# Per-slot completion semaphores for the weight-preparation DMAs (down and up pair stores, raw attention weight loads) in a raw Bass macaron block

A Trainium2 kernel in raw Bass, reviewed for correctness before it was run.

## The reference

~~~python
import numpy as np
import jax
import jax.numpy as jnp
def _softmax(x, axis=-1):
    return jax.nn.softmax(x, axis=axis)
def _gelu(x):
    return jax.nn.gelu(x, approximate=True)
def _silu(x):
    return jax.nn.silu(x)
def _sigmoid(x):
    return jax.nn.sigmoid(x)
def _layernorm(x, axis=-1, eps=1e-05):
    m = jnp.mean(x, axis=axis, keepdims=True)
    v = jnp.var(x, axis=axis, keepdims=True)
    return (x - m) / jnp.sqrt(v + eps)
def _scatter_add(tgt, idx, src, axis=0):
    return tgt.at[idx].add(src)
def _segment_sum(src, seg, n):
    return jax.ops.segment_sum(src, seg, n)
kernel_name = 'mk_macaron_d1_jaxref_r4_000b4e'
def setup_inputs(seed: int=0):
    np.random.seed(seed)
    _w = jnp.asarray
    def _L0_attn_setup():
        import jax, jax.numpy as jnp
        import numpy as np
        B, S, HIDDEN, H = (4, 1024, 512, 16)
        HD = HIDDEN // H
        def apply_rope(x, inv_freq):
            seq_len = x.shape[1]
            t = jnp.arange(seq_len, dtype=jnp.float32)[:, None]
            angle = t * inv_freq[None, :]
            sin = jnp.sin(angle)[None, :, None, :]
            cos = jnp.cos(angle)[None, :, None, :]
            x1, x2 = (x[..., ::2], x[..., 1::2])
            return jnp.concatenate([x1 * cos - x2 * sin, x1 * sin + x2 * cos], axis=-1)
        key = jax.random.key(seed)
        ks = jax.random.split(key, 5)
        x = jax.random.normal(ks[0], (B, S, HIDDEN), dtype=jnp.float32)
        scale = 1.0 / np.sqrt(HIDDEN)
        wq = jax.random.normal(ks[1], (HIDDEN, HIDDEN), dtype=jnp.float32) * scale
        wk = jax.random.normal(ks[2], (HIDDEN, HIDDEN), dtype=jnp.float32) * scale
        wv = jax.random.normal(ks[3], (HIDDEN, HIDDEN), dtype=jnp.float32) * scale
        wo = jax.random.normal(ks[4], (HIDDEN, HIDDEN), dtype=jnp.float32) * scale
        inv_freq = (1.0 / 10000.0 ** (np.arange(0, HD, 2, dtype=np.float32) / HD)).astype(np.float32)
        inv_freq = jnp.asarray(inv_freq)
        return {'x': x, 'wq': wq, 'wk': wk, 'wv': wv, 'wo': wo, 'inv_freq': inv_freq}
    _L0_attn_in = _L0_attn_setup()
    def _L0_ffn_setup():
        import jax, jax.numpy as jnp
        import numpy as np
        B, S, D, H = (4, 512, 512, 2048)
        def fwht(x):
            orig_shape = x.shape
            n = orig_shape[-1]
            x = x.reshape(-1, n)
            h = 1
            while h < n:
                xb = x.reshape(-1, n // (2 * h), 2, h)
                a = xb[:, :, 0, :]
                b = xb[:, :, 1, :]
                x = jnp.stack([a + b, a - b], axis=2).reshape(-1, n)
                h *= 2
            scale = jnp.asarray(1.0 / np.sqrt(n), dtype=x.dtype)
            return (x * scale).reshape(orig_shape)
        key = jax.random.key(seed)
        kx, k1, k2, k3 = jax.random.split(key, 4)
        x = jax.random.normal(kx, (B, S, D), dtype=jnp.float32)
        W1 = jax.random.normal(k1, (H, D), dtype=jnp.float32) * (1.0 / np.sqrt(D))
        W2 = jax.random.normal(k2, (D, H), dtype=jnp.float32) * (1.0 / np.sqrt(H))
        W3 = jax.random.normal(k3, (H, D), dtype=jnp.float32) * (1.0 / np.sqrt(D))
        return {'x': x, 'W1': W1, 'W2': W2, 'W3': W3}
    _L0_ffn_in = _L0_ffn_setup()
    _d = {'L0_attn_x': _L0_attn_in['x'], 'L0_attn_wq': _L0_attn_in['wq'], 'L0_attn_wk': _L0_attn_in['wk'], 'L0_attn_wv': _L0_attn_in['wv'], 'L0_attn_wo': _L0_attn_in['wo'], 'L0_attn_inv_freq': _L0_attn_in['inv_freq'], 'L0_ffn_W1': _L0_ffn_in['W1'], 'L0_ffn_W2': _L0_ffn_in['W2'], 'L0_ffn_W3': _L0_ffn_in['W3']}
    _x0 = _d['L0_attn_x']
    _d['L0_attn_x'] = jax.random.normal(jax.random.fold_in(jax.random.key(seed), 1), (4, 1024, 512), dtype=_x0.dtype)
    del _x0
    return _d
def reference(L0_attn_x, L0_attn_wq, L0_attn_wk, L0_attn_wv, L0_attn_wo, L0_attn_inv_freq, L0_ffn_W1, L0_ffn_W2, L0_ffn_W3):
    def _L0_attn_ref(x, wq, wk, wv, wo, inv_freq):
        import jax, jax.numpy as jnp
        import numpy as np
        B, S, HIDDEN, H = (4, 1024, 512, 16)
        HD = HIDDEN // H
        def apply_rope(x, inv_freq):
            seq_len = x.shape[1]
            t = jnp.arange(seq_len, dtype=jnp.float32)[:, None]
            angle = t * inv_freq[None, :]
            sin = jnp.sin(angle)[None, :, None, :]
            cos = jnp.cos(angle)[None, :, None, :]
            x1, x2 = (x[..., ::2], x[..., 1::2])
            return jnp.concatenate([x1 * cos - x2 * sin, x1 * sin + x2 * cos], axis=-1)
        b, s, _ = x.shape
        q = (x @ wq.T).reshape(b, s, H, HD)
        k = (x @ wk.T).reshape(b, s, H, HD)
        v = (x @ wv.T).reshape(b, s, H, HD)
        q = apply_rope(q, inv_freq)
        k = apply_rope(k, inv_freq)
        scores = jnp.einsum('bshd,bstd->bsht', q, k) / jnp.sqrt(jnp.float32(HD))
        weights = jax.nn.softmax(scores, axis=-1)
        attn = jnp.einsum('bsht,bstd->bshd', weights, v)
        attn = attn.reshape(b, s, HIDDEN)
        return attn @ wo.T
    def _L0_ffn_ref(x, W1, W2, W3):
        import jax, jax.numpy as jnp
        import numpy as np
        B, S, D, H = (4, 512, 512, 2048)
        def fwht(x):
            orig_shape = x.shape
            n = orig_shape[-1]
            x = x.reshape(-1, n)
            h = 1
            while h < n:
                xb = x.reshape(-1, n // (2 * h), 2, h)
                a = xb[:, :, 0, :]
                b = xb[:, :, 1, :]
                x = jnp.stack([a + b, a - b], axis=2).reshape(-1, n)
                h *= 2
            scale = jnp.asarray(1.0 / np.sqrt(n), dtype=x.dtype)
            return (x * scale).reshape(orig_shape)
        up_gate = jnp.einsum('bsd,hd->bsh', x, W1)
        up_lin = jnp.einsum('bsd,hd->bsh', x, W3)
        hidden = jax.nn.silu(up_gate) * up_lin
        hidden = fwht(hidden)
        out = jnp.einsum('bsh,dh->bsd', hidden, W2)
        return out
    x = L0_attn_x
    x = x + 0.5 * _L0_ffn_ref(_layernorm(x, axis=-1), L0_ffn_W1, L0_ffn_W2, L0_ffn_W3)
    x = x + _L0_attn_ref(_layernorm(x, axis=-1), L0_attn_wq, L0_attn_wk, L0_attn_wv, L0_attn_wo, L0_attn_inv_freq)
    x = x + 0.5 * _L0_ffn_ref(_layernorm(x, axis=-1), L0_ffn_W1, L0_ffn_W2, L0_ffn_W3)
    return x
_drawn_inputs = setup_inputs
def setup_inputs(seed=0):
    import zlib
    import numpy as np
    out = dict(_drawn_inputs(seed))
    spreads = {}
    factors = {}
    for name, (base, spread) in spreads.items():
        noise = np.random.default_rng([zlib.crc32(name.encode()), seed]).standard_normal(out[name].shape)
        drawn = base * np.exp(spread * noise) if base else spread * noise
        out[name] = jnp.asarray(drawn.astype(out[name].dtype))
    for name, factor in factors.items():
        out[name] = (out[name] * factor).astype(out[name].dtype)
    return out
~~~

## The kernel before

This version failed with a semaphore race:

~~~text
SemaphoreRace: Activation (I-2528) waits for semaphore $111 s_down_stored >= 16, which can be met by SP (I-61) (incremented it to 16) and also by SP (I-64) (incremented it to 32): on hardware the wait may pass after either.
~~~

~~~python
from contextlib import ExitStack
import numpy as np
import concourse.bass as bass
from concourse import mybir
FP32 = mybir.dt.float32
FP32R = mybir.dt.float32r
ALU = mybir.AluOpType
ACT = mybir.ActivationFunctionType
AX = mybir.AxisListType
B, S, D, HID = 4, 1024, 512, 2048
HEADS = 16
HD = D // HEADS
NF = HD // 2
P = 128
TOK = 512
TILES = B * S // TOK
SUBS = TOK // P
KT = D // P
HT = HID // P
POS = S // P
EPS = 1e-5
DOWN_SCALE = 0.5 / float(np.sqrt(HID))
SCORE_SCALE = 1.0 / float(np.sqrt(HD))
Q, K, V, O = range(4)
ADDS_TILE = 4
class Count:
    def __init__(self, sem):
        self.sem, self.start, self.k = sem, 0, 0
    def mark(self, ins):
        ins.then_inc(self.sem, 1)
        self.k += 1
        return self.start + self.k
def wide(ap, dim, n):
    shape = list(ap.shape)
    shape[dim] = n
    return ap.broadcast_to(shape)
def build(nc, x, up_raw, w2t, attn_raw, inv_freq, hadamard, identity, out):
    ctx = ExitStack()
    with ctx:
        def sb(name, shape, dt=FP32):
            return ctx.enter_context(nc.sbuf_tensor(name, shape, dt))
        def sem(name):
            return ctx.enter_context(nc.semaphore(name))
        up_pairs = nc.dram_tensor("up_pairs", [HT, P, 2 * 2 * KT * P], FP32).ap()
        down_pairs = nc.dram_tensor("down_pairs", [HT, P, 2 * D], FP32).ap()
        w_attn = sb("w_attn", [P, 4, 2, KT, D], FP32R)
        w_up = sb("w_up", [P, 2, 2, 2, KT, P], FP32R)
        w_down = sb("w_down", [P, 2, 2, D], FP32R)
        xt = [sb(f"xt{i}", [P, 2, KT, TOK], FP32R) for i in range(2)]
        hid = sb("hid", [P, 2, 2, TOK], FP32R)
        gated = sb("gated", [P, 2, TOK])
        x_in = sb("x_in", [P, SUBS, D])
        x_mid = sb("x_mid", [P, SUBS, D])
        x_out = sb("x_out", [P, SUBS, D])
        tok = sb("tok", [P, 4 * SUBS, D])
        prod = sb("prod", [P, 2, 2 * HEADS * HD])
        scores = sb("scores", [P, HEADS, HEADS])
        head_max = sb("head_max", [P, HEADS])
        head_sum = sb("head_sum", [P, HEADS])
        cos_t = sb("cos_t", [P, TILES * SUBS, NF])
        sin_t = sb("sin_t", [P, TILES * SUBS, NF])
        ident = sb("ident", [P, P])
        hada = sb("hada", [P, P])
        freq = sb("freq", [P, NF])
        stats = sb("stats", [P, SUBS, 6])
        mean_var = sb("mean_var", [P, SUBS, 2])
        rstd = sb("rstd", [P, SUBS])
        eps = sb("eps", [P, SUBS])
        mixed = sb("mixed", [P, HEADS, HD])
        carrier = sb("carrier", [P, 2])
        minus_half = sb("minus_half", [P, SUBS])
        acc = ctx.enter_context(nc.psum_tensor("acc", [P, SUBS, TOK], FP32))
        gu = ctx.enter_context(nc.psum_tensor("gu", [P, 4, TOK], FP32))
        s_const = sem("s_const")
        s_w2 = sem("s_w2")
        s_x = sem("s_x")
        s_attn_raw = sem("s_attn_raw")
        s_up_raw = [sem(f"s_up_raw{i}") for i in range(2)]
        s_up_loaded = [sem(f"s_up_loaded{i}") for i in range(2)]
        s_down_loaded = [sem(f"s_down_loaded{i}") for i in range(2)]
        s_up_stored = sem("s_up_stored")
        s_down_stored = sem("s_down_stored")
        s_out_stored = sem("s_out_stored")
        s_tabs = sem("s_tabs")
        s_trig = sem("s_trig")
        s_angle = sem("s_angle")
        s_fwht = sem("s_fwht")
        s_had_ps = sem("s_had_ps")
        s_down_hi = sem("s_down_hi")
        s_down_lo = sem("s_down_lo")
        s_up_hi = sem("s_up_hi")
        s_up_lo = sem("s_up_lo")
        s_wattn = sem("s_wattn")
        s_up_done = sem("s_up_done")
        s_silu = sem("s_silu")
        s_h = sem("s_h")
        s_hid_hi = sem("s_hid_hi")
        s_hid_lo = sem("s_hid_lo")
        s_down_done = sem("s_down_done")
        s_added = sem("s_added")
        s_var = sem("s_var")
        s_eps = sem("s_eps")
        s_rstd = sem("s_rstd")
        s_ln = sem("s_ln")
        s_xt_ps = sem("s_xt_ps")
        s_xt_hi = sem("s_xt_hi")
        s_xt_lo = sem("s_xt_lo")
        s_wo = sem("s_wo")
        s_x2 = sem("s_x2")
        s_mid = sem("s_mid")
        s_qk = sem("s_qk")
        s_rope = sem("s_rope")
        s_v_ps = sem("s_v_ps")
        s_v = sem("s_v")
        s_shift = sem("s_shift")
        s_exp = sem("s_exp")
        s_attn = sem("s_attn")
        s_dve = sem("s_dve")
        s_pool = sem("s_pool")
        block = ctx.enter_context(nc.Block())
        LAST = TILES - 1
        x_v = x.rearrange("(i s p) d -> i p s d", p=P, s=SUBS)
        out_v = out.rearrange("(i s p) d -> i p s d", p=P, s=SUBS)
        @block.sync
        def _(sp):
            def up_slot(u):
                return w_up[:, u].rearrange("p a b c d -> p (a b c d)").bitcast(FP32)
            def down_slot(u):
                return w_down[:, u].rearrange("p a n -> p (a n)").bitcast(FP32)
            def slab(pairs, j):
                return pairs[bass.ds(j, 1)].rearrange("o p n -> p (o n)")
            sp.dma_start(tok[:], w2t.rearrange("a p n -> p a n")).then_inc(s_w2, 16)
            sp.dma_start(hada[:], hadamard).then_inc(s_const, 16)
            sp.dma_start(ident[:], identity).then_inc(s_const, 16)
            sp.dma_start(freq[:], wide(inv_freq.rearrange("(a f) -> a f", a=1), 0, P)).then_inc(s_const, 16)
            sp.dma_start(x_in[:], x_v[0]).then_inc(s_x, 16)
            for j in range(2):
                sp.dma_start(prod[:, j, :], up_raw[j]).then_inc(s_up_raw[j], 16)
            for a in range(HT):
                sp.wait_ge(s_down_hi, a + 1)
                sp.wait_ge(s_down_lo, a + 1)
                sp.dma_start(down_pairs[a], down_slot(a % 2)).then_inc(s_down_stored, 16)
            sp.wait_ge(s_down_stored, 16 * HT)
            for m in range(4):
                sp.dma_start(tok[:, 4 * m:4 * m + 4, :], attn_raw[m]).then_inc(s_attn_raw, 16)
            for j in range(2):
                sp.dma_start(down_slot(j), down_pairs[j]).then_inc(s_down_loaded[j], 16)
            with sp.Fori(0, HT // 2 - 1) as jj:
                for u in range(2):
                    sp.wait_ge(s_up_hi, 2 * jj + u + 1)
                    sp.wait_ge(s_up_lo, 2 * jj + u + 1)
                    sp.dma_start(slab(up_pairs, 2 * jj + u), up_slot(u)).then_inc(s_up_stored, 16)
                    sp.dma_start(prod[:, u, :],
                                 slab(up_raw, 2 * jj + u + 2)).then_inc(s_up_raw[u], 16)
                    sp.wait_ge(s_down_done, 2 * jj + u + 1)
                    sp.dma_start(down_slot(u), slab(down_pairs, 2 * jj + u + 2)).then_inc(s_down_loaded[u], 16)
            for u in range(2):
                j = HT - 2 + u
                sp.wait_ge(s_up_hi, j + 1)
                sp.wait_ge(s_up_lo, j + 1)
                sp.dma_start(up_pairs[j], up_slot(u)).then_inc(s_up_stored, 16)
            sp.wait_ge(s_up_stored, 16 * HT)
            def load_up(j, u):
                sp.dma_start(up_slot(u), slab(up_pairs, j)).then_inc(s_up_loaded[u], 16)
            def load_down(j, u):
                sp.dma_start(down_slot(u), slab(down_pairs, j)).then_inc(s_down_loaded[u], 16)
            def weights(b):
                with sp.Fori(0, HT // 2) as jj:
                    for u in range(2):
                        sp.wait_ge(s_up_done, HT * b + 2 * jj + u - 1)
                        load_up(2 * jj + u, u)
                        sp.wait_ge(s_down_done, HT * b + 2 * jj + u - 1)
                        load_down(2 * jj + u, u)
            sp.wait_ge(s_mid, 1)
            sp.dma_start(x_in[:], x_v[1]).then_inc(s_x, 16)
            def iteration(i, last):
                weights(2 * i - 1)
                if not last:
                    sp.wait_ge(s_mid, i + 1)
                    sp.dma_start(x_in[:].rearrange("p s d -> p s d"),
                                 x_v[bass.ds(i + 1, 1)].rearrange("o p s d -> p (o s) d")).then_inc(s_x, 16)
                weights(2 * i)
                sp.wait_ge(s_added, SUBS * (2 * i + 1))
                sp.dma_start(out_v[bass.ds(i - 1, 1)].rearrange("o p s d -> p (o s) d"), x_out[:]).then_inc(s_out_stored, 16)
            with sp.Fori(1, LAST) as i:
                iteration(i, False)
            iteration(LAST, True)
            weights(2 * TILES - 1)
            sp.wait_ge(s_added, SUBS * 2 * TILES)
            sp.dma_start(out_v[LAST], x_out[:]).then_inc(s_out_stored, 16)
            sp.wait_ge(s_out_stored, 16 * TILES)
        @block.tensor
        def _(pe):
            def products(o, w_hi, w_lo, m_hi, m_lo, first, last):
                nc.tensor.matmul(o, w_hi, m_hi, start=first, stop=False)
                nc.tensor.matmul(o, w_hi, m_lo, start=False, stop=False)
                return nc.tensor.matmul(o, w_lo, m_hi, start=False, stop=last)
            def up(n, u, X):
                for w in range(2):
                    for k in range(KT):
                        ins = products(gu[:, 2 * u + w, :], w_up[:, u, 0, w, k, :], w_up[:, u, 1, w, k, :],
                                       X[:, 0, k, :], X[:, 1, k, :], k == 0, k == KT - 1)
                ins.then_inc(s_up_done, 1)
            def down(n, u, first, last):
                pe.wait_ge(s_hid_lo, n + 1)
                for s in range(SUBS):
                    ins = products(acc[:, s, :], hid[:, u, 0, s * P:(s + 1) * P], hid[:, u, 1, s * P:(s + 1) * P],
                                   w_down[:, u, 0, :], w_down[:, u, 1, :], first, last)
                ins.then_inc(s_down_done, 1)
            def transposes(src, bank, ks):
                for k in ks:
                    for s in range(SUBS):
                        ins = nc.tensor.transpose(bank[:, k, s * P:(s + 1) * P], tok[:, src(s), k * P:(k + 1) * P], ident[:])
                    ins.then_inc(s_xt_ps, 1)
            def ffn(b, X, build, before_build=None, src=None, first_block=False):
                n0 = HT * b
                def slabs(j, jj, u, kind):
                    if kind == "up":
                        if first_block:
                            pe.wait_ge(s_up_hi, j + 1)
                            pe.wait_ge(s_up_lo, j + 1)
                        else:
                            pe.wait_ge(s_up_loaded[u], 16 * (HT // 2 * (b - 1) + jj + 1))
                    else:
                        pe.wait_ge(s_down_loaded[u], 16 * (HT // 2 * b + jj + 1))
                slabs(0, 0, 0, "up")
                up(n0, 0, X)
                slabs(1, 0, 1, "up")
                up(n0 + 1, 1, X)
                if not first_block:
                    pe.wait_ge(s_added, SUBS * b)
                else:
                    pe.wait_ge(s_down_lo, HT)
                    pe.wait_ge(s_down_hi, HT)
                slabs(0, 0, 0, "down")
                down(n0, 0, True, False)
                with pe.Fori(1, HT // 2) as jj:
                    for u in range(2):
                        slabs(2 * jj + u, jj, u, "up")
                        pe.wait_ge(s_h, n0 + 2 * jj + u - 1)
                        up(n0 + 2 * jj + u, u, X)
                        v = 1 - u
                        slabs(2 * jj + u - 1, jj - v, v, "down")
                        down(n0 + 2 * jj + u - 1, v, False, False)
                if build:
                    before_build()
                    pe.wait_ge(s_h, n0 + HT - 1)
                    transposes(src, gu, (0, 1))
                    pe.wait_ge(s_h, n0 + HT)
                    transposes(src, gu, (2, 3))
                slabs(HT - 1, HT // 2 - 1, 1, "down")
                down(n0 + HT - 1, 1, False, True)
            def project(m, o, X, s):
                for k in range(KT):
                    ins = products(o, X[:, 0, k, s * P:(s + 1) * P], X[:, 1, k, s * P:(s + 1) * P],
                                   w_attn[:, m, 0, k, :], w_attn[:, m, 1, k, :], k == 0, k == KT - 1)
                return ins
            def qkv(i, X, ln, build, first):
                pe.wait_ge(s_xt_lo, 4 * (build + 1))
                for s in range(SUBS):
                    if s < 2:
                        if not first:
                            pe.wait_ge(s_x2, SUBS * (i - 1) + 2 * s + 2)
                    else:
                        pe.wait_ge(s_rope, SUBS * i + s - 1)
                    for m in (Q, K):
                        ins = project(m, gu[:, 2 * (s % 2) + m, :], X, s)
                    ins.then_inc(s_qk, 1)
                    if s == 1 and not first:
                        pe.wait_ge(s_ln, ln + 1)
                        transposes(lambda t: 12 + t, acc, range(KT))
                for s in range(SUBS):
                    pe.wait_ge(s_rope, SUBS * i + s // 2 + 3)
                    project(V, gu[:, s, :], X, s).then_inc(s_v_ps, 1)
            pe.wait_ge(s_const, 48)
            pe.wait_ge(s_fwht, 1)
            for a in range(HT):
                if a >= 4:
                    pe.wait_ge(s_down_hi, a - 3)
                    pe.wait_ge(s_down_lo, a - 3)
                nc.tensor.matmul(acc[:, a % 4, :], hada[:], tok[:, a, :], start=True, stop=True).then_inc(s_had_ps, 1)
            pe.wait_ge(s_ln, 1)
            for k in range(KT):
                for s in range(SUBS):
                    ins = nc.tensor.transpose(gu[:, k, s * P:(s + 1) * P], x_mid[:, s, k * P:(k + 1) * P], ident[:])
                ins.then_inc(s_xt_ps, 1)
            pe.wait_ge(s_xt_lo, 4)
            ffn(0, xt[0], False, first_block=True)
            pe.wait_ge(s_ln, 2)
            transposes(lambda s: 12 + s, acc, range(KT))
            pe.wait_ge(s_wattn, 4)
            qkv(0, xt[0], None, 1, True)
            pe.wait_ge(s_ln, 3)
            pe.wait_ge(s_v, SUBS)
            transposes(lambda s: 12 + s, gu, range(KT))
            def wo(i, build):
                pe.wait_ge(s_xt_lo, 4 * (build + 1))
                for s in range(SUBS):
                    project(O, gu[:, s, :], xt[1], s).then_inc(s_wo, 1)
            def iteration(i, last):
                e, l = 3 + 4 * (i - 1), 3 + 3 * (i - 1)
                pe.wait_ge(s_xt_lo, 4 * e)
                ffn(2 * i - 1, xt[0], True, lambda: pe.wait_ge(s_attn, SUBS * i), lambda s: 2 * s)
                wo(i, e)
                pe.wait_ge(s_ln, l + 1)
                transposes(lambda s: 12 + s, acc, range(KT))
                qkv(i, xt[0], l + 1, e + 1, False)
                pe.wait_ge(s_xt_lo, 4 * (e + 3))
                pe.wait_ge(s_v, SUBS * (i + 1))
                ffn(2 * i, xt[1], not last, lambda: pe.wait_ge(s_ln, l + 3), lambda s: 12 + s)
            with pe.Fori(1, LAST) as i:
                iteration(i, False)
            iteration(LAST, True)
            e, l = 3 + 4 * LAST - 1, 3 + 3 * LAST - 1
            pe.wait_ge(s_attn, SUBS * TILES)
            pe.wait_ge(s_h, HT * (2 * TILES - 1))
            transposes(lambda s: 2 * s, gu, range(KT))
            wo(TILES, e)
            pe.wait_ge(s_ln, l + 1)
            pe.wait_ge(s_added, SUBS * (2 * TILES - 1))
            transposes(lambda s: 12 + s, acc, range(KT))
            pe.wait_ge(s_xt_lo, 4 * (e + 2))
            pe.wait_ge(s_x2, SUBS * TILES)
            ffn(2 * TILES - 1, xt[1], False)
        @block.scalar
        def _(act):
            def silu(n, u, wait):
                act.wait_ge(s_up_done, n + 1)
                if wait:
                    act.wait_ge(s_hid_lo, n - 1)
                nc.scalar.activation(gated[:, u, :], gu[:, 2 * u, :], ACT.Silu).then_inc(s_silu, 1)
            def hid_high(n, u, wait):
                act.wait_ge(s_h, n + 1)
                if wait:
                    act.wait_ge(s_down_done, n - 1)
                nc.scalar.activation(hid[:, u, 0, :], gated[:, u, :], ACT.Copy).then_inc(s_hid_hi, 1)
            def xt_high(X, bank, build):
                for k in range(KT):
                    act.wait_ge(s_xt_ps, 4 * build + k + 1)
                    nc.scalar.activation(X[:, 0, k, :], bank[:, k, :], ACT.Copy).then_inc(s_xt_hi, 1)
            def ffn(b, attention):
                n0 = HT * b
                if attention is None:
                    with act.Fori(0, HT // 2) as jj:
                        for u in range(2):
                            silu(n0 + 2 * jj + u, u, True)
                            hid_high(n0 + 2 * jj + u, u, True)
                else:
                    with act.Fori(0, 2) as h:
                        for j in range(HT // 2):
                            silu(n0 + 8 * h + j, j % 2, True)
                            hid_high(n0 + 8 * h + j, j % 2, True)
                            if j == HT // 4:
                                exp(attention + h)
            def exp(c):
                act.wait_ge(s_shift, c + 1)
                nc.scalar.activation(scores[:], scores[:], ACT.Exp, scale=SCORE_SCALE).then_inc(s_exp, 1)
            act.wait_ge(s_angle, 1)
            nc.scalar.activation(sin_t[:, 0:POS], sin_t[:, 0:POS], ACT.Sin).then_inc(s_trig, 1)
            nc.scalar.activation(cos_t[:, 0:POS], cos_t[:, 0:POS], ACT.Sin).then_inc(s_trig, 1)
            act.wait_ge(s_trig, 2)
            for r in range(1, B):
                nc.scalar.activation(sin_t[:, r * POS:(r + 1) * POS], sin_t[:, 0:POS], ACT.Copy).then_inc(s_trig, 1)
                nc.scalar.activation(cos_t[:, r * POS:(r + 1) * POS], cos_t[:, 0:POS], ACT.Copy).then_inc(s_trig, 1)
            for a in range(HT):
                act.wait_ge(s_had_ps, a + 1)
                if a >= 2:
                    act.wait_ge(s_down_stored, 16 * (a - 1))
                nc.scalar.activation(w_down[:, a % 2, 0, :], acc[:, a % 4, :], ACT.Copy, scale=DOWN_SCALE).then_inc(s_down_hi, 1)
            xt_high(xt[0], gu, 0)
            def up_high(n, jj, u, wait):
                act.wait_ge(s_up_raw[u], 16 * (jj + 1))
                if wait:
                    act.wait_ge(s_up_done, n - 1)
                    act.wait_ge(s_up_stored, 16 * (n - 1))
                nc.scalar.activation(w_up[:, u, 0].rearrange("p a b c -> p (a b c)"), prod[:, u, :], ACT.Copy).then_inc(s_up_hi, 1)
            up_high(0, 0, 0, False)
            up_high(1, 0, 1, False)
            for u in range(2):
                silu(u, u, False)
                hid_high(u, u, False)
            with act.Fori(1, HT // 2) as jj:
                for u in range(2):
                    up_high(2 * jj + u, jj, u, True)
                    silu(2 * jj + u, u, True)
                    hid_high(2 * jj + u, u, True)
            def move_x(i):
                act.wait_ge(s_added, SUBS * (2 * i) if not isinstance(i, int) or i > 0 else SUBS)
                act.wait_ge(s_ln, 3 + 3 * (i - 1) + 1 if not isinstance(i, int) or i > 0 else 2)
                if not isinstance(i, int) or i > 0:
                    act.wait_ge(s_x2, SUBS * i)
                nc.scalar.activation(x_mid[:], x_in[:], ACT.Copy).then_inc(s_mid, 1)
            def values(i):
                for s in range(SUBS):
                    act.wait_ge(s_v_ps, SUBS * i + s + 1)
                    nc.scalar.activation(tok[:, 8 + s, :], gu[:, s, :], ACT.Copy).then_inc(s_v, 1)
            xt_high(xt[0], acc, 1)
            move_x(0)
            values(0)
            xt_high(xt[0], gu, 2)
            for c in range(2):
                exp(c)
            def iteration(i, last):
                e = 3 + 4 * (i - 1)
                ffn(2 * i - 1, SUBS * (i - 1) + 2)
                xt_high(xt[1], gu, e)
                xt_high(xt[0], acc, e + 1)
                move_x(i)
                xt_high(xt[1], acc, e + 2)
                values(i)
                ffn(2 * i, SUBS * i)
                if not last:
                    xt_high(xt[0], gu, e + 3)
            with act.Fori(1, LAST) as i:
                iteration(i, False)
            iteration(LAST, True)
            for c in (SUBS * TILES - 2, SUBS * TILES - 1):
                exp(c)
            e = 3 + 4 * LAST - 1
            xt_high(xt[1], gu, e)
            xt_high(xt[1], acc, e + 1)
            ffn(2 * TILES - 1, None)
        @block.gpsimd
        def _(pool):
            nc.gpsimd.memset(minus_half[:], -0.5).then_inc(s_tabs, 1)
            nc.gpsimd.memset(eps[:], EPS).then_inc(s_tabs, 1)
            nc.gpsimd.iota(scores[:].rearrange("p a b -> p (a b)")[:, 0:POS], pattern=[[P, POS]], base=0,
                           channel_multiplier=1, allow_small_or_imprecise_dtypes=True).then_inc(s_tabs, 1)
            pool.wait_ge(s_tabs, 3)
            def inverse_root(l):
                pool.wait_ge(s_var, l + 1)
                nc.gpsimd.tensor_tensor(rstd[:], mean_var[:, :, 1], eps[:], ALU.add).then_inc(s_eps, 1)
                pool.wait_ge(s_eps, l + 1)
                nc.gpsimd.tensor_tensor(rstd[:], rstd[:], minus_half[:], ALU.pow).then_inc(s_rstd, 1)
            inverse_root(0)
            for m in range(4):
                pool.wait_ge(s_attn_raw, 16 * (m + 1))
                raw = tok[:, 4 * m:4 * m + 4, :]
                nc.gpsimd.tensor_copy(w_attn[:, m, 0], raw).then_inc(s_pool, 1)
                pool.wait_ge(s_pool, m + 1)
                nc.gpsimd.tensor_tensor(w_attn[:, m, 1], raw, w_attn[:, m, 0].bitcast(FP32), ALU.subtract).then_inc(s_wattn, 1)
            with pool.Fori(1, 3 + 3 * LAST) as l:
                inverse_root(l)
        @block.vector
        def _(dve):
            chain = Count(s_dve)
            def link(ins):
                dve.wait_ge(s_dve, chain.mark(ins))
            def carry(sem, value):
                dve.wait_ge(sem, value)
                nc.vector.tensor_copy(carrier[:, 1:2], carrier[:, 0:1])
            def h_and_low(n, u, wait, between, wait_dve=True):
                dve.wait_ge(s_silu, n + 1)
                nc.vector.tensor_tensor(gated[:, u, :], gated[:, u, :], gu[:, 2 * u + 1, :], ALU.mult).then_inc(s_h, 1)
                between()
                dve.wait_ge(s_hid_hi, n + 1)
                nc.vector.tensor_tensor(hid[:, u, 1, :], gated[:, u, :], hid[:, u, 0, :].bitcast(FP32), ALU.subtract)\
                    .then_inc(s_hid_lo, 1)
            def xt_low(X, bank, build):
                for k in range(KT):
                    dve.wait_ge(s_xt_hi, 4 * build + k + 1)
                    nc.vector.tensor_tensor(X[:, 1, k, :], bank[:, k, :], X[:, 0, k, :].bitcast(FP32), ALU.subtract)\
                        .then_inc(s_xt_lo, 1)
            def layer_norm(src, dst, l):
                for s in range(SUBS):
                    at = chain.mark(nc.vector.bn_stats(stats[:, s, :], src[:, s, :]))
                carry(s_dve, at)
                for s in range(SUBS):
                    ins = nc.vector.bn_aggr(mean_var[:, s, :], stats[:, s, :])
                ins.then_inc(s_var, 1)
                dve.wait_ge(s_rstd, l + 1)
                for s in range(SUBS):
                    ins = nc.vector.tensor_scalar(dst(s), src[:, s, :], mean_var[:, s, 0:1], rstd[:, s:s + 1],
                                                  ALU.subtract, ALU.mult)
                ins.then_inc(s_ln, 1)
            def add_sums(b, src, dst):
                dve.wait_ge(s_down_done, HT * (b + 1))
                for s in range(SUBS):
                    ins = nc.vector.tensor_tensor(dst[:, s, :], src[:, s, :], acc[:, s, :], ALU.add)
                    ins.then_inc(s_added, 1)
            def heads(ap):
                return ap.rearrange("p (h d) -> p h d", h=HEADS)
            def tok_at(slot):
                if isinstance(slot, int):
                    return heads(tok[:, slot, :])
                return tok[:, bass.ds(slot, 1), :].rearrange("p o (h d) -> p (o h) d", h=HEADS)
            def qk_piece(s, g, half):
                q, k = tok_at(2 * s), tok_at(2 * s + 1)
                o = prod[:, half, :].rearrange("p (h t d) -> p h t d", h=2, t=HEADS)
                return nc.vector.tensor_tensor(
                    o, wide(q[:, 2 * g:2 * g + 2, None, :], 2, HEADS), wide(k[:, None, :, :], 1, 2), ALU.mult)
            def pv_piece(s, g, half):
                v = tok_at(8 + s)
                o = prod[:, half, :].rearrange("p (h d t) -> p h d t", h=2, d=HD)
                return nc.vector.tensor_tensor(
                    o, wide(scores[:, 2 * g:2 * g + 2, None, :], 2, HD),
                    wide(v.rearrange("p t d -> p d t")[:, None, :, :], 1, 2), ALU.mult)
            def qk_sum(g, half):
                return nc.vector.tensor_reduce(scores[:, 2 * g:2 * g + 2, :],
                                               prod[:, half, :].rearrange("p (h t d) -> p h t d", h=2, t=HEADS), AX.X, ALU.add)
            def pv_sum(s, g, half):
                return nc.vector.tensor_reduce(mixed[:, 2 * g:2 * g + 2, :],
                                               prod[:, half, :].rearrange("p (h d t) -> p h d t", h=2, d=HD), AX.X, ALU.add)
            def shift(last_sum, c):
                dve.wait_ge(s_dve, last_sum)
                link(nc.vector.tensor_reduce(head_max[:], scores[:], AX.X, ALU.max))
                nc.vector.tensor_tensor(scores[:], scores[:], wide(head_max[:, :, None], 2, HEADS), ALU.subtract)\
                    .then_inc(s_shift, 1)
            def row_sums(c):
                dve.wait_ge(s_exp, c + 1)
                link(nc.vector.tensor_reduce(head_sum[:], scores[:], AX.X, ALU.add))
                chain.mark(nc.vector.reciprocal(head_sum[:], head_sum[:]))
            PIECES = HEADS // 2
            CHAIN_SUB = 4 * PIECES + 3
            def attention_sub(s, c, step):
                for j in range(HT // 2):
                    g = 2 * (j % 4)
                    at = []
                    piece = qk_piece if j < 4 else pv_piece
                    def first():
                        at.append(chain.mark(piece(s, g, 0)))
                    if j == HT // 4:
                        step(j, lambda: None)
                        row_sums(c)
                        first()
                    else:
                        step(j, first)
                    at.append(chain.mark(piece(s, g + 1, 1)))
                    for half in range(2):
                        dve.wait_ge(s_dve, at[half])
                        done = chain.mark(qk_sum(g + half, half) if j < 4 else pv_sum(s, g + half, half))
                    if j == HT // 4 - 1:
                        shift(done, c)
                    if j == HT // 2 - 1:
                        dve.wait_ge(s_dve, done)
                        nc.vector.tensor_tensor(tok_at(2 * s), mixed[:], wide(head_sum[:, :, None], 2, HD),
                                                ALU.mult).then_inc(s_attn, 1)
            def ffn(b, subs, c):
                n0 = HT * b
                if subs is None:
                    with dve.Fori(0, HT // 2) as jj:
                        for u in range(2):
                            h_and_low(n0 + 2 * jj + u, u, True, lambda: None)
                    return
                start = chain.start + chain.k
                with dve.Fori(0, 2) as h:
                    chain.start, chain.k = start + CHAIN_SUB * h, 0
                    attention_sub(h + subs, c + h, lambda j, between: h_and_low(n0 + 8 * h + j, j % 2, True, between))
                    assert chain.k == CHAIN_SUB, chain.k
                chain.start, chain.k = start + 2 * CHAIN_SUB, 0
            def rope(i, s):
                dve.wait_ge(s_qk, SUBS * i + s + 1)
                src = gu[:, 2 * (s % 2):2 * (s % 2) + 2, :].rearrange("p m (h f e) -> p (m h) f e", h=HEADS, e=2)
                x1, x2 = src[:, :, :, 0], src[:, :, :, 1]
                dst = tok[:, 2 * s:2 * s + 2, :].rearrange("p m (h e f) -> p (m h) e f", h=HEADS, e=2)
                def table(t):
                    if isinstance(i, int):
                        a = t[:, SUBS * i + s:SUBS * i + s + 1, :]
                    else:
                        a = t[:, bass.ds(SUBS * i + s, 1), :]
                    return wide(a, 1, 2 * HEADS)
                def tmp(r, part):
                    return prod[:, r, :].rearrange("p (e h f) -> p e h f", e=2, h=2 * HEADS)[:, part]
                at = []
                for r, part, a, t in ((0, 0, x1, cos_t), (0, 1, x2, sin_t), (1, 0, x1, sin_t), (1, 1, x2, cos_t)):
                    ins = nc.vector.tensor_tensor(tmp(r, part), a, table(t), ALU.mult)
                    at.append(chain.mark(ins))
                dve.wait_ge(s_dve, at[1])
                nc.vector.tensor_tensor(dst[:, :, 0, :], tmp(0, 0), tmp(0, 1), ALU.subtract)
                dve.wait_ge(s_dve, at[3])
                link(nc.vector.tensor_tensor(dst[:, :, 1, :], tmp(1, 0), tmp(1, 1), ALU.add))
                nc.vector.tensor_copy(carrier[:, 1:2], carrier[:, 0:1]).then_inc(s_rope, 1)
            link(nc.vector.memset(carrier[:], 0.0))
            dve.wait_ge(s_x, 16)
            layer_norm(x_in, lambda s: x_mid[:, s, :], 0)
            dve.wait_ge(s_const, 48)
            dve.wait_ge(s_tabs, 3)
            pos = scores[:].rearrange("p a b -> p (a b)")[:, 0:POS]
            angle = gated[:, 0, 0:POS * NF].rearrange("p (a b) -> p a b", a=POS)
            turns = gated[:, 1, 0:POS * NF].rearrange("p (a b) -> p a b", a=POS)
            link(nc.vector.tensor_tensor(angle, wide(pos[:, :, None], 2, NF), wide(freq[:, None, :], 1, POS), ALU.mult))
            MAGIC = 1.5 * 2.0 ** 23
            TWO_PI = 2.0 * np.pi
            C1 = 6.28125
            C2 = float(np.float32(np.round((TWO_PI - C1) * 2.0 ** 21) / 2.0 ** 21))
            C3 = float(np.float32(TWO_PI - C1 - C2))
            LIMIT = float(np.float32(3.1415925))
            for table, quarter in ((sin_t, 0.0), (cos_t, 0.25)):
                r = table[:, 0:POS]
                link(nc.vector.tensor_scalar(turns, angle, float(1.0 / TWO_PI), quarter, ALU.mult, ALU.add))
                link(nc.vector.tensor_scalar(turns, turns, MAGIC, None, ALU.add))
                link(nc.vector.tensor_scalar(turns, turns, MAGIC, None, ALU.subtract))
                link(nc.vector.scalar_tensor_tensor(r, turns, -C1, angle, ALU.mult, ALU.add))
                link(nc.vector.scalar_tensor_tensor(r, turns, -C2, r, ALU.mult, ALU.add))
                link(nc.vector.scalar_tensor_tensor(r, turns, -C3, r, ALU.mult, ALU.add))
                if quarter:
                    link(nc.vector.tensor_scalar(r, r, float(np.pi / 2), None, ALU.add))
                link(nc.vector.tensor_scalar(r, r, LIMIT, -LIMIT, ALU.min, ALU.max))
            nc.vector.tensor_copy(carrier[:, 1:2], carrier[:, 0:1]).then_inc(s_angle, 1)
            dve.wait_ge(s_w2, 16)
            for st in (1, 2, 4, 8):
                v = tok[:].rearrange("p (g e t) n -> p g e (t n)", e=2, t=st)
                a, b = v[:, :, 0, :], v[:, :, 1, :]
                link(nc.vector.tensor_tensor(b, a, b, ALU.subtract))
                link(nc.vector.scalar_tensor_tensor(a, a, 2.0, b, ALU.mult, ALU.subtract))
            nc.vector.tensor_copy(carrier[:, 1:2], carrier[:, 0:1]).then_inc(s_fwht, 1)
            for a in range(HT):
                dve.wait_ge(s_down_hi, a + 1)
                nc.vector.scalar_tensor_tensor(w_down[:, a % 2, 1, :], acc[:, a % 4, :], DOWN_SCALE,
                                               w_down[:, a % 2, 0, :].bitcast(FP32), ALU.mult, ALU.subtract).then_inc(s_down_lo, 1)
            xt_low(xt[0], gu, 0)
            def up_low(n, u):
                dve.wait_ge(s_up_hi, n + 1)
                nc.vector.tensor_tensor(w_up[:, u, 1].rearrange("p a b c -> p (a b c)"), prod[:, u, :],
                                        w_up[:, u, 0].rearrange("p a b c -> p (a b c)").bitcast(FP32), ALU.subtract).then_inc(s_up_lo, 1)
            up_low(0, 0)
            up_low(1, 1)
            for u in range(2):
                h_and_low(u, u, False, lambda: None)
            with dve.Fori(1, HT // 2) as jj:
                for u in range(2):
                    up_low(2 * jj + u, u)
                    h_and_low(2 * jj + u, u, True, lambda: None)
            normed = lambda s: tok[:, 12 + s, :]
            dve.wait_ge(s_wattn, 4)
            add_sums(0, x_in, x_in)
            dve.wait_ge(s_added, SUBS)
            layer_norm(x_in, normed, 1)
            xt_low(xt[0], acc, 1)
            dve.wait_ge(s_trig, 2 * B)
            for s in range(SUBS):
                rope(0, s)
            dve.wait_ge(s_x, 32)
            layer_norm(x_in, normed, 2)
            xt_low(xt[0], gu, 2)
            dve.wait_ge(s_v, SUBS)
            for s in range(2):
                attention_sub(s, s, lambda j, between: between())
            def after_attention(i, l):
                if not (isinstance(i, int) and i == 0):
                    dve.wait_ge(s_mid, i)
                for s in range(SUBS):
                    dve.wait_ge(s_wo, SUBS * (i - 1) + s + 1)
                    nc.vector.tensor_tensor(x_out[:, s, :], x_mid[:, s, :], gu[:, s, :], ALU.add).then_inc(s_x2, 1)
                dve.wait_ge(s_x2, SUBS * i)
                layer_norm(x_out, normed, l)
            def iteration(i, last):
                e, l = 3 + 4 * (i - 1), 3 + 3 * (i - 1)
                ffn(2 * i - 1, 2, SUBS * (i - 1) + 2)
                xt_low(xt[1], gu, e)
                add_sums(2 * i - 1, x_in, x_in)
                dve.wait_ge(s_added, SUBS * 2 * i)
                layer_norm(x_in, normed, l)
                xt_low(xt[0], acc, e + 1)
                dve.wait_ge(s_out_stored, 16 * (i - 1))
                after_attention(i, l + 1)
                rope(i, 0)
                rope(i, 1)
                xt_low(xt[1], acc, e + 2)
                rope(i, 2)
                rope(i, 3)
                if not last:
                    dve.wait_ge(s_x, 16 * (i + 2))
                    layer_norm(x_in, normed, l + 2)
                carry(s_v, SUBS * (i + 1))
                ffn(2 * i, 0, SUBS * i)
                if not last:
                    xt_low(xt[0], gu, e + 3)
                add_sums(2 * i, x_out, x_out)
            start = chain.start + chain.k
            PER = 3 * SUBS + 4 * CHAIN_SUB + 5 * SUBS
            with dve.Fori(1, LAST) as i:
                chain.start, chain.k = start + PER * (i - 1), 0
                iteration(i, False)
            chain.start, chain.k = start + PER * (LAST - 1), 0
            iteration(LAST, True)
            for s in range(2, SUBS):
                attention_sub(s, SUBS * LAST + s, lambda j, between: between())
            e, l = 3 + 4 * LAST - 1, 3 + 3 * LAST - 1
            xt_low(xt[1], gu, e)
            dve.wait_ge(s_out_stored, 16 * LAST)
            after_attention(TILES, l)
            xt_low(xt[1], acc, e + 1)
            ffn(2 * TILES - 1, None, None)
            add_sums(2 * TILES - 1, x_out, x_out)
def hadamard_128():
    h = np.ones((1, 1), np.float32)
    while h.shape[0] < P:
        h = np.block([[h, h], [h, -h]]).astype(np.float32)
    return h
def kernel(L0_attn_x, L0_attn_wq, L0_attn_wk, L0_attn_wv, L0_attn_wo, L0_attn_inv_freq, L0_ffn_W1, L0_ffn_W2, L0_ffn_W3):
    import concourse.bacc as bacc
    from concourse.bass_utils import run_bass_kernel_spmd
    def contraction_major(w, n):
        return np.asarray(w).reshape(-1, n, KT, P).transpose(0, 3, 2, 1)
    w1, w3 = contraction_major(L0_ffn_W1, P), contraction_major(L0_ffn_W3, P)
    arrays = {
        "x": np.asarray(L0_attn_x).reshape(B * S, D),
        "up_raw": np.stack([w1, w3], axis=2).reshape(HT, P, 2 * KT * P),
        "w2t": np.asarray(L0_ffn_W2).T.reshape(HT, P, D),
        "attn_raw": np.stack([contraction_major(w, D)[0] for w in (L0_attn_wq, L0_attn_wk, L0_attn_wv, L0_attn_wo)]),
        "inv_freq": np.asarray(L0_attn_inv_freq),
        "hadamard": hadamard_128(),
        "identity": np.eye(P, dtype=np.float32),
    }
    arrays = {name: np.ascontiguousarray(a) for name, a in arrays.items()}
    nc = bacc.Bacc("TRN2", target_bir_lowering=False, num_devices=1)
    aps = [nc.dram_tensor(name, a.shape, FP32, kind="ExternalInput").ap() for name, a in arrays.items()]
    out = nc.dram_tensor("out", (B * S, D), FP32, kind="ExternalOutput").ap()
    build(nc, *aps, out)
    r = run_bass_kernel_spmd(nc, [arrays], core_ids=[0])
    return r.results[0]["out"].reshape(B, S, D)
~~~

## The change

The kernel prepares split high/low weight pairs once, stores them to DRAM scratch, and then streams them through two SBUF slots for sixteen FFN blocks interleaved with per-token head attention. This version gives each staging slot its own store semaphore (`s_down_stored[u]`, `s_up_stored[u]`) and each raw attention matrix its own load semaphore (`s_attn_raw[m]`). Every wait then names one DMA in flight, and the wait values are rescaled to per-slot counts.

~~~diff
--- before.py
+++ after.py
@@ -73,14 +73,14 @@
         gu = ctx.enter_context(nc.psum_tensor("gu", [P, 4, TOK], FP32))
         s_const = sem("s_const")
         s_w2 = sem("s_w2")
         s_x = sem("s_x")
-        s_attn_raw = sem("s_attn_raw")
+        s_attn_raw = [sem(f"s_attn_raw{m}") for m in range(4)]
         s_up_raw = [sem(f"s_up_raw{i}") for i in range(2)]
         s_up_loaded = [sem(f"s_up_loaded{i}") for i in range(2)]
         s_down_loaded = [sem(f"s_down_loaded{i}") for i in range(2)]
-        s_up_stored = sem("s_up_stored")
-        s_down_stored = sem("s_down_stored")
+        s_up_stored = [sem(f"s_up_stored{i}") for i in range(2)]
+        s_down_stored = [sem(f"s_down_stored{i}") for i in range(2)]
         s_out_stored = sem("s_out_stored")
         s_tabs = sem("s_tabs")
         s_trig = sem("s_trig")
         s_angle = sem("s_angle")
@@ -138,29 +138,31 @@
                 sp.dma_start(prod[:, j, :], up_raw[j]).then_inc(s_up_raw[j], 16)
             for a in range(HT):
                 sp.wait_ge(s_down_hi, a + 1)
                 sp.wait_ge(s_down_lo, a + 1)
-                sp.dma_start(down_pairs[a], down_slot(a % 2)).then_inc(s_down_stored, 16)
-            sp.wait_ge(s_down_stored, 16 * HT)
+                sp.dma_start(down_pairs[a], down_slot(a % 2)).then_inc(s_down_stored[a % 2], 16)
+            for u in range(2):
+                sp.wait_ge(s_down_stored[u], 8 * HT)
             for m in range(4):
-                sp.dma_start(tok[:, 4 * m:4 * m + 4, :], attn_raw[m]).then_inc(s_attn_raw, 16)
+                sp.dma_start(tok[:, 4 * m:4 * m + 4, :], attn_raw[m]).then_inc(s_attn_raw[m], 16)
             for j in range(2):
                 sp.dma_start(down_slot(j), down_pairs[j]).then_inc(s_down_loaded[j], 16)
             with sp.Fori(0, HT // 2 - 1) as jj:
                 for u in range(2):
                     sp.wait_ge(s_up_hi, 2 * jj + u + 1)
                     sp.wait_ge(s_up_lo, 2 * jj + u + 1)
-                    sp.dma_start(slab(up_pairs, 2 * jj + u), up_slot(u)).then_inc(s_up_stored, 16)
+                    sp.dma_start(slab(up_pairs, 2 * jj + u), up_slot(u)).then_inc(s_up_stored[u], 16)
                     sp.dma_start(prod[:, u, :],
                                  slab(up_raw, 2 * jj + u + 2)).then_inc(s_up_raw[u], 16)
                     sp.wait_ge(s_down_done, 2 * jj + u + 1)
                     sp.dma_start(down_slot(u), slab(down_pairs, 2 * jj + u + 2)).then_inc(s_down_loaded[u], 16)
             for u in range(2):
                 j = HT - 2 + u
                 sp.wait_ge(s_up_hi, j + 1)
                 sp.wait_ge(s_up_lo, j + 1)
-                sp.dma_start(up_pairs[j], up_slot(u)).then_inc(s_up_stored, 16)
-            sp.wait_ge(s_up_stored, 16 * HT)
+                sp.dma_start(up_pairs[j], up_slot(u)).then_inc(s_up_stored[u], 16)
+            for u in range(2):
+                sp.wait_ge(s_up_stored[u], 8 * HT)
             def load_up(j, u):
                 sp.dma_start(up_slot(u), slab(up_pairs, j)).then_inc(s_up_loaded[u], 16)
             def load_down(j, u):
                 sp.dma_start(down_slot(u), slab(down_pairs, j)).then_inc(s_down_loaded[u], 16)
@@ -364,16 +366,16 @@
                 nc.scalar.activation(cos_t[:, r * POS:(r + 1) * POS], cos_t[:, 0:POS], ACT.Copy).then_inc(s_trig, 1)
             for a in range(HT):
                 act.wait_ge(s_had_ps, a + 1)
                 if a >= 2:
-                    act.wait_ge(s_down_stored, 16 * (a - 1))
+                    act.wait_ge(s_down_stored[a % 2], 16 * (a // 2))
                 nc.scalar.activation(w_down[:, a % 2, 0, :], acc[:, a % 4, :], ACT.Copy, scale=DOWN_SCALE).then_inc(s_down_hi, 1)
             xt_high(xt[0], gu, 0)
             def up_high(n, jj, u, wait):
                 act.wait_ge(s_up_raw[u], 16 * (jj + 1))
                 if wait:
                     act.wait_ge(s_up_done, n - 1)
-                    act.wait_ge(s_up_stored, 16 * (n - 1))
+                    act.wait_ge(s_up_stored[u], 16 * jj)
                 nc.scalar.activation(w_up[:, u, 0].rearrange("p a b c -> p (a b c)"), prod[:, u, :], ACT.Copy).then_inc(s_up_hi, 1)
             up_high(0, 0, 0, False)
             up_high(1, 0, 1, False)
             for u in range(2):
@@ -433,9 +435,9 @@
                 pool.wait_ge(s_eps, l + 1)
                 nc.gpsimd.tensor_tensor(rstd[:], rstd[:], minus_half[:], ALU.pow).then_inc(s_rstd, 1)
             inverse_root(0)
             for m in range(4):
-                pool.wait_ge(s_attn_raw, 16 * (m + 1))
+                pool.wait_ge(s_attn_raw[m], 16)
                 raw = tok[:, 4 * m:4 * m + 4, :]
                 nc.gpsimd.tensor_copy(w_attn[:, m, 0], raw).then_inc(s_pool, 1)
                 pool.wait_ge(s_pool, m + 1)
                 nc.gpsimd.tensor_tensor(w_attn[:, m, 1], raw, w_attn[:, m, 0].bitcast(FP32), ALU.subtract).then_inc(s_wattn, 1)
~~~

## The check

The check is the build for the chip, then a run in the instruction-level simulator with its race detector on. The run must end, and the outputs must be finite and agree with the reference within bounds. The ways it can end:

A. it passes
B. a data race: two accesses to the same memory (SBUF, PSUM or DRAM) that nothing orders, a PSUM bank conflict among them
C. a semaphore race: a wait that different increments can meet, or an increment or clear that is not ordered with a wait and can change what the wait sees
D. deadlock or hang: instructions wait on each other for ever, whether the build finds the cycle, the simulator stops, or the run times out
E. NaN or inf turns up in an output or on the way
F. wrong values: finite, but they differ from the reference by more than the check allows
G. a read of memory that was never written or still holds another tile's data, or an access out of bounds
H. the build refuses the kernel: no space, an operand or instruction that the hardware rules do not allow, or a check of the builder such as low-precision accumulation
I. the chip stops the program with an error

## The review, before the run

Constants used below: HT=16, TILES=8, LAST=7, SUBS=4, KT=4.

**Changed semaphores (highest risk)**
- `s_down_stored[a % 2]`: ACT waits `16 * (a // 2)` before rewriting slot a%2. For a=2 that is 16 (store 0). For a=15 it is 112 (stores 1, 3, …, 13).
- The next increment on that semaphore is store a. SP issues it only after `sp.wait_ge(s_down_hi, a + 1)`, which follows this ACT wait, so only one DMA can meet it.
- SP's closing wait is `8 * HT` = 128, which is 8 stores × 16 and therefore the full total.
- `s_up_stored[u]`: ACT waits `16 * jj` for slab 2jj+u, which means jj stores on that slot, the last being slab n-2. Store n needs `s_up_hi` ≥ n+1, which comes after the wait. The totals are 7 in the Fori plus 1 in the tail, giving 128 per slot.
- `s_attn_raw[m]`: one DMA each, waited at 16.

**Other DMA semaphores, checked for the same fault**
- `s_const` has three DMAs in flight, and both waits ask for the total of 48.
- `s_up_raw[u]` is refilled only after `s_up_hi` and `s_up_lo` of that slab.
- `s_up_loaded[u]` and `s_down_loaded[u]`: load n waits for up or down n-2 to finish, and PE waited for load n-2 before that. The counts `16 * (HT // 2 * (b - 1) + jj + 1)` and `16 * (HT // 2 * b + jj + 1)` match 8 loads per slot per block.
- `s_x`: each reload follows `s_mid`, which follows a layer norm after DVE's previous `s_x` wait.
- `s_out_stored`: DVE waits `16 * (i - 1)`. The next store needs `s_added` from later in the same iteration.

**DRAM scratch**
Both pair tensors are fully stored, and SP waits for both slots before the first reload.

**Deadlock**
- In block 0, `up_high(2jj)` needs store 2jj-2. SP reaches that store after `down(2jj-3)`, which needs only earlier ACT, DVE, PE and SP work.
- In block 2i-1, `s_attn` ≥ 4i needs h(15) and hid_lo(15). Those need only `down(13)`, which PE has already issued, so waiting before `down(15)` is safe.
- `exp(attention + h)` at j=4 follows DVE's `shift` at j=3. DVE runs `h_and_low` for j=4 before `row_sums`.
- SP's wait on `s_added` before the next `weights` does not depend on the weights it delays.

**Counts**
- Transpose builds 0..31 give `s_xt_lo` = 128 = 4*(e+2) with e=30.
- Layer norms 0..23 match the Pool loop `Fori(1, 3 + 3 * LAST)`.
- The DVE chain has 4*8+3 = 35 marks per attention sub. Each iteration of `Fori(1, LAST)` has 12+140+20 = 172 = PER.
- Exp indices run 0..31 in order on both engines.

**SBUF and PSUM reuse**
- gu banks: `up` waits `s_h` ≥ n-1. QK waits on `s_x2` or `s_rope`, V waits on `s_rope`, and later users wait on `s_v`.
- acc: transposes follow `s_added` through `s_ln`, and the first `down` waits `s_added`.
- xt[0] and xt[1]: each rewrite waits on transposes that PE issues after its last read.
- tok 12–15 are rewritten only after the earlier build's `s_xt_hi`. tok 0–11 are protected by `s_wattn`, and then by rope order.
- x_in, x_mid and x_out are ordered by `s_mid`, `s_x2` and `s_out_stored`.
- DVE read-after-write in attention and rope waits on `s_dve`. Reuse of `prod[half]` is only write-after-read on one in-order engine.

**Capacity, layout, numerics**
- SBUF is about 204.5 KiB per partition, and PSUM uses all 8 banks. About five semaphores are added, which is well inside 256.
- The Hadamard split H16⊗H128, the `0.5/sqrt(HID)` scale, interleaved rope, max-shifted exp and three-product FP32R matmuls agree with the reference.
- Every buffer is written before it is read.

**Least trust**
The steady-state `iteration(i)` on DVE and ACT deserves least trust. The previous run stopped at ACT's wait in the weight preparation, so that run gives no evidence for the register-valued waits there. Reading them found no gap.

Chances: A 0.74, B 0.08, C 0.06, D 0.04, E 0.01, F 0.04, G 0.01, H 0.01, I 0.01

Forecast: A

## The result

The version failed with a data race.

~~~text
RaceCondition: Single-core race (core 0)
WRITE(prod) without proper synchronization with prior op READ(prod) which is DVE instruction #177, but this WRITE is only synchronized with DVE instructions through #176.
Prior Instruction I-3502 : DVE TensorReduce wait:S[s_dve]>=58 out=[dt.float32@scores_set:[[256, 128], [1, 32]]] in=[dt.float32@prod_set:[[2048, 128], [32, 32], [1, 32]]] op=AluOpType.add axis=AxisListType.X  update:S[s_dve]++1
Current Instruction I-3505 : DVE TensorTensor out=[dt.float32@prod_set:[[2048, 128], [1, 1024]]] in=[dt.float32@tok_set+128:[[8192, 128], [32, 2], [0, 16], [1, 32]], dt.float32@tok_set+512:[[8192, 128], [0, 2], [1, 512]]] op=AluOpType.mult  update:S[s_dve]++1
~~~

## The repair

A later version passed the same check. Against the failing version:

~~~diff
--- before.py
+++ after.py
@@ -67,7 +67,7 @@
         rstd = sb("rstd", [P, SUBS])
         eps = sb("eps", [P, SUBS])
         mixed = sb("mixed", [P, HEADS, HD])
-        carrier = sb("carrier", [P, 2])
+        carrier = sb("carrier", [P, 64])
         minus_half = sb("minus_half", [P, SUBS])
         acc = ctx.enter_context(nc.psum_tensor("acc", [P, SUBS, TOK], FP32))
         gu = ctx.enter_context(nc.psum_tensor("gu", [P, 4, TOK], FP32))
@@ -448,9 +448,13 @@
             chain = Count(s_dve)
             def link(ins):
                 dve.wait_ge(s_dve, chain.mark(ins))
+            places = iter(range(1, 64))
+            def small_copy():
+                at = next(places)
+                return nc.vector.tensor_copy(carrier[:, at:at + 1], carrier[:, 0:1])
             def carry(sem, value):
                 dve.wait_ge(sem, value)
-                nc.vector.tensor_copy(carrier[:, 1:2], carrier[:, 0:1])
+                small_copy()
             def h_and_low(n, u, wait, between, wait_dve=True):
                 dve.wait_ge(s_silu, n + 1)
                 nc.vector.tensor_tensor(gated[:, u, :], gated[:, u, :], gu[:, 2 * u + 1, :], ALU.mult).then_inc(s_h, 1)
@@ -463,10 +467,14 @@
                     dve.wait_ge(s_xt_hi, 4 * build + k + 1)
                     nc.vector.tensor_tensor(X[:, 1, k, :], bank[:, k, :], X[:, 0, k, :].bitcast(FP32), ALU.subtract)\
                         .then_inc(s_xt_lo, 1)
+            def l_is_later(l):
+                return not isinstance(l, int) or l > 0
             def layer_norm(src, dst, l):
                 for s in range(SUBS):
                     at = chain.mark(nc.vector.bn_stats(stats[:, s, :], src[:, s, :]))
                 carry(s_dve, at)
+                if l_is_later(l):
+                    carry(s_ln, l)
                 for s in range(SUBS):
                     ins = nc.vector.bn_aggr(mean_var[:, s, :], stats[:, s, :])
                 ins.then_inc(s_var, 1)
@@ -510,16 +518,19 @@
                     .then_inc(s_shift, 1)
             def row_sums(c):
                 dve.wait_ge(s_exp, c + 1)
+                dve.wait_ge(s_attn, c)
                 link(nc.vector.tensor_reduce(head_sum[:], scores[:], AX.X, ALU.add))
                 chain.mark(nc.vector.reciprocal(head_sum[:], head_sum[:]))
             PIECES = HEADS // 2
             CHAIN_SUB = 4 * PIECES + 3
             def attention_sub(s, c, step):
+                free = [chain.start + chain.k] * 2
                 for j in range(HT // 2):
                     g = 2 * (j % 4)
                     at = []
                     piece = qk_piece if j < 4 else pv_piece
                     def first():
+                        dve.wait_ge(s_dve, free[0])
                         at.append(chain.mark(piece(s, g, 0)))
                     if j == HT // 4:
                         step(j, lambda: None)
@@ -527,10 +538,11 @@
                         first()
                     else:
                         step(j, first)
+                    dve.wait_ge(s_dve, free[1])
                     at.append(chain.mark(piece(s, g + 1, 1)))
                     for half in range(2):
                         dve.wait_ge(s_dve, at[half])
-                        done = chain.mark(qk_sum(g + half, half) if j < 4 else pv_sum(s, g + half, half))
+                        done = free[half] = chain.mark(qk_sum(g + half, half) if j < 4 else pv_sum(s, g + half, half))
                     if j == HT // 4 - 1:
                         shift(done, c)
                     if j == HT // 2 - 1:
@@ -563,6 +575,7 @@
                     return wide(a, 1, 2 * HEADS)
                 def tmp(r, part):
                     return prod[:, r, :].rearrange("p (e h f) -> p e h f", e=2, h=2 * HEADS)[:, part]
+                dve.wait_ge(s_dve, chain.start + chain.k)
                 at = []
                 for r, part, a, t in ((0, 0, x1, cos_t), (0, 1, x2, sin_t), (1, 0, x1, sin_t), (1, 1, x2, cos_t)):
                     ins = nc.vector.tensor_tensor(tmp(r, part), a, table(t), ALU.mult)
@@ -571,8 +584,8 @@
                 nc.vector.tensor_tensor(dst[:, :, 0, :], tmp(0, 0), tmp(0, 1), ALU.subtract)
                 dve.wait_ge(s_dve, at[3])
                 link(nc.vector.tensor_tensor(dst[:, :, 1, :], tmp(1, 0), tmp(1, 1), ALU.add))
-                nc.vector.tensor_copy(carrier[:, 1:2], carrier[:, 0:1]).then_inc(s_rope, 1)
-            link(nc.vector.memset(carrier[:], 0.0))
+                small_copy().then_inc(s_rope, 1)
+            link(nc.vector.memset(carrier[:, 0:1], 0.0))
             dve.wait_ge(s_x, 16)
             layer_norm(x_in, lambda s: x_mid[:, s, :], 0)
             dve.wait_ge(s_const, 48)
@@ -598,14 +611,14 @@
                 if quarter:
                     link(nc.vector.tensor_scalar(r, r, float(np.pi / 2), None, ALU.add))
                 link(nc.vector.tensor_scalar(r, r, LIMIT, -LIMIT, ALU.min, ALU.max))
-            nc.vector.tensor_copy(carrier[:, 1:2], carrier[:, 0:1]).then_inc(s_angle, 1)
+            small_copy().then_inc(s_angle, 1)
             dve.wait_ge(s_w2, 16)
             for st in (1, 2, 4, 8):
                 v = tok[:].rearrange("p (g e t) n -> p g e (t n)", e=2, t=st)
                 a, b = v[:, :, 0, :], v[:, :, 1, :]
                 link(nc.vector.tensor_tensor(b, a, b, ALU.subtract))
                 link(nc.vector.scalar_tensor_tensor(a, a, 2.0, b, ALU.mult, ALU.subtract))
-            nc.vector.tensor_copy(carrier[:, 1:2], carrier[:, 0:1]).then_inc(s_fwht, 1)
+            small_copy().then_inc(s_fwht, 1)
             for a in range(HT):
                 dve.wait_ge(s_down_hi, a + 1)
                 nc.vector.scalar_tensor_tensor(w_down[:, a % 2, 1, :], acc[:, a % 4, :], DOWN_SCALE,
~~~

## Which parts matter

Each of these was run through the same check:

- the repair without its part at lines 466 to 470 (from `def layer_norm(src, dst, l):`) of the failing version: passed the check
- the repair without its part at lines 574 to 608 (from `nc.vector.tensor_copy(carrier[:, 1:2], carrier[:, 0:1]).then_inc(s_rop`) of the failing version: passed the check
- only the part of the repair at lines 466 to 470 (from `def layer_norm(src, dst, l):`) of the failing version: failed with a data race ("RaceCondition: Single-core race (core 0) / WRITE(carrier) without proper synchronization with prior op WRITE(carrier) which is DVE instruction #117, but this WRITE is only synchronized with DVE instructions through #116. / Prior Instruction I-3411 : DVE TensorCopy wait:S[s_dve]>=33 out=[dt.float32@carrier_set+1:[[2, 128], [1, 1]]] in=[dt.float32@carrier_set:[[2, 128], [1, 1]]] ")
- only the part of the repair at lines 70 to 453 (from `carrier = sb("carrier", [P, 2])`) of the failing version: failed with a data race, as before
- only the part of the repair at lines 513 to 518 (from `link(nc.vector.tensor_reduce(head_sum[:], scores[:], AX.X, ALU.add))`) of the failing version: failed with a data race, as before
- the repair without its part at lines 523 to 530 (from `at.append(chain.mark(piece(s, g, 0)))`) of the failing version: failed with a data race, as before

## Why

The stop is not in the changed lines. It is in `attention_sub`, on the scratch buffer `prod`, in code the change did not touch. The repair leaves the new per-slot semaphores alone and the repaired version passes, so the check finds no fault in them. The earlier version stopped at a semaphore race, so its run showed nothing about this place.

**Placing the two instructions.** Counting `s_dve` marks on the vector engine:
- the memset of `carrier` gives 1, `layer_norm` 0 brings it to 5, and the angle to 6;
- the sine table (7 links) brings it to 13 and the cosine table (8) to 21;
- the four Hadamard stages bring it to 29, and `layer_norm` 1 to 33;
- four ropes of 5 marks bring it to 53, and `layer_norm` 2 to 57.

`attention_sub(0, 0, …)` then starts. At j=0 `piece(s, 0, 0)` is mark 58 and `piece(s, 1, 1)` is mark 59. `qk_sum(0, 0)` waits for 58 and is mark 60. `qk_sum(1, 1)` waits for 59 and is mark 61.

The message's prior instruction waits for `S[s_dve]>=58` and reads `prod` half 0, so it is `qk_sum(0, 0)`. The current one reads `tok_set+128`, which is 2·g·32 with g=2. It is therefore `piece(s, 2, 0)` at j=1, writing half 0 again.

**The missing wait.** The newest wait before that write is the one for 59, which reaches #176, the second piece. The reduce that read half 0 is #177, with mark 60, and nothing has waited for 60. Half 1 has the same gap: at j=1 nothing waits for mark 61. From j=5 to j=7 the pv pieces overwrite both halves the same way. At j=4 the waits in `shift` and `row_sums` already cover the earlier sums.

**What repairs it.** Three pieces work together:
- `free = [chain.start + chain.k] * 2`
- `dve.wait_ge(s_dve, free[0])` and `dve.wait_ge(s_dve, free[1])` before the pieces
- `done = free[half] = chain.mark(...)`

Without the two waits (lines 523 to 530) the repair fails as before, so as a pair they are necessary to it. They are real waits for the reader's completion, a cure rather than a way around the check.

**What does not matter, or is not enough alone.**
- The extra `carry(s_ln, l)` (lines 466 to 470) can be left out and the check passes. Applied alone it makes a new race: two copies in a row write `carrier[:, 1:2]`.
- The wider `carrier` with `small_copy` gives each such copy in the traced program its own column, which a loop rewrites on every pass. Its definition and its use in `carry` alone (lines 70 to 453) fail as before, and its uses at lines 574 to 608 can be left out.
- Lines 513 to 518 (the `s_attn` wait and the definition of `free`) alone also fail as before.

**Not settled.** No run removes only the `s_attn` wait or only the wait at the head of `rope`. By reading, `s_dve` waits that stand between the last read and the overwrite already cover both. The `free` lines alone as a complete repair: not run.

## On a chip

Probably only the checker objects. The Trainium skill's "PSUM — Partial Sum Buffer" calls the engine's queue strict FIFO, and its "VectorE: DVE Perf Modes" shows the last input consumed before the drain that ends an instruction; here a second reduce also stands between the read and the overwrite. That page measured stale data only for read-after-write, says that some instructions start before the earlier ones finish, and measures no write-after-read case, so harmlessness is not proved.

## The review in hindsight

The review found the exact place and waved it through: "Reuse of `prod[half]` is only write-after-read on one in-order engine." It assumed that program order on one engine counts as an order for this check. No line of code or page was cited for that, and the race detector does not grant it between these two DVE instructions.

The sentence before, "DVE read-after-write in attention and rope waits on `s_dve`", was right. It should have prompted the matching question: which wait consumes the mark of each sum? In the code `done` is overwritten by half 1, and it is waited on only at j=3 (through `shift`) and j=7. At the other steps of the unrolled subs no wait reaches the sums' marks before the next pieces overwrite `prod`.

The review counted 35 marks per sub and so had the marks in hand, but it matched them against `PER` and not against waits.

"Least trust" went to the steady-state `iteration(i)`. The fault shows earlier, in the unrolled first attention sub. The review of the changed semaphores was correct, and B had 0.08.

## What to carry to other kernels

When a check treats unsynchronised same-engine accesses as races, test write-after-read and write-after-write as strictly as read-after-write. For every reused scratch half, name the mark of its last reader and the wait that covers that mark before the next write. When an earlier run stopped early, the code beyond the stop is untested, even if the change under review is correct. A helper write added to carry a wait is itself a write to check against the previous write to its destination, as the extra carry alone showed by racing on `carrier`.
